# A change to a kernel

A Trainium2 kernel in raw Bass. Each change is traced through the code before it is run; then its result is given, and at the end why.

## The inputs

From the reference program:

~~~python
kernel_name = 'mk_lm_tower_d1_tok_ids4096_r4_e9ab71'
~~~

The reference program's inputs, by name, type and shape:

~~~text
x: int32 [16, 1024]
L0_tok_wte: float32 [1025, 64]
L0_tok_w1: float32 [1024, 64]
L0_tok_b1: float32 [64]
L0_tok_w2: float32 [64, 1024]
L0_tok_b2: float32 [1024]
L0_ffn_W: float32 [1024, 1024]
L0_ffn_bias: float32 [1024]
L0_ffn_A: float32 [16, 16, 1024]
L0_ffn_Bf: float32 [16, 1024, 16]
L0_ffn_coeffs: float32 [16]
L0_ffn_scales: float32 [16]
~~~

## The kernel

This version passes the check below. Parts that the changes do not touch are left out, as marked.

~~~python
import numpy as np
import concourse.bass as bass
from concourse import mybir
from concourse.alu_op_type import AluOpType as ALU
from contextlib import ExitStack
F32 = mybir.dt.float32
F32R = mybir.dt.float32r
I32 = mybir.dt.int32
U32 = mybir.dt.uint32
ACT = mybir.ActivationFunctionType
AX = mybir.AxisListType
P = 128
NSEQ, T, L = 16, 1024, 1024
E = 64
J = 16
VOCAB = 1024
NT = T // P
NE, R = 16, 16
ER = NE * R
KC = L // P
HALF = T // 2
EPS = 1e-5
GAP = 112.0
TOPK = 6
PAD = J
SPAN = PAD + T
XW = 32
NX = 8
def ge(eng, sem, count):
    if not isinstance(count, int) or count > 0:
        eng.wait_ge(sem, count)
def wait_alone(eng, sem, count, passed):
    eng.wait_ge(sem, count)
    if not isinstance(count, int):
        eng.sem_inc(passed, 1)
def tower_kernel(nc, ids, wte, w1, b1, w2, b2, wT, bias, aT, bfT, coeffs, scales,
                 ident, dft, idft, acf, lags, out, force_general=False):
    ctx = ExitStack()
    with ctx:
        def sb(name, shape, dt=F32):
            return ctx.enter_context(nc.sbuf_tensor(name, shape, dt))
        def ps(name, shape):
            return ctx.enter_context(nc.psum_tensor(name, shape, F32))
        def sem(name):
            return ctx.enter_context(nc.semaphore(name))
        xbar_twice = nc.dram_tensor("xbar_twice", (2 * L,), F32, kind="Internal").ap()
# ... lines 47 to 70 left out
        et_hh = [sb(f"et_hh{p}", [P, SPAN + 8], F32R) for p in range(2)]
        hT = [sb(f"hT{p}", [P, T]) for p in range(2)]
        u_hi = [sb(f"u_hi{p}", [P, T], F32R) for p in range(2)]
        u_lo = [sb(f"u_lo{p}", [P, T], F32R) for p in range(2)]
        xT = [sb(f"xT{p}", [P, NT // 2 * P], F32R) for p in range(2)]
        a_sb = [sb(f"a_sb{p}", [P, NT]) for p in range(2)]
# ... lines 77 to 114 left out
        b_hi, b_lo = w_hi[E:E + 1, :], w_lo[E:E + 1, :]
        bias_hi, bias_lo = u_hi[1][0:1, :], u_lo[1][0:1, :]
        g_hi, g_lo = u_hi[1][96:97, :], u_lo[1][96:97, :]
        def hankel(c):
            tile = (P * c + 512) > L
            return lagged[tile][:, P * c - 512 * tile:P * c - 512 * tile + 512]
# ... lines 121 to 126 left out
        def tiles_of(seq, odd_tiles):
            return seq.rearrange("p (j two n) -> p j two n", two=2, n=P)[:, :, odd_tiles, :]
        def pair_bank(bank, odd_tiles):
            return bank[E * odd_tiles:E * odd_tiles + E, :].rearrange("p (j n) -> p j n", n=P)
        def y_view(hh):
            return (mix_ps, sum_ps)[hh][:, 0:4 * (E + 3)].rearrange("p (j two n) -> p j two n", j=2, two=2)
        def in_pairs(rows):
            if len(rows.shape) == 2:
                return rows.rearrange("p (two j) -> p j two", two=2)
            return rows.rearrange("p (two j) n -> p j two n", two=2)
# ... lines 137 to 139 left out
        wT_in = [sem(f"wT_in{n}") for n in range(KC // 2)]
        zeros_set = sem("zeros_set")
        pads_hi = sem("pads_hi")
        pads_set = sem("pads_set")
        odd_sum_set = sem("odd_sum_set")
        shift_hi_set = sem("shift_hi_set")
        shift_set = sem("shift_set")
        pad_conv_done = sem("pad_conv_done")
        pad_conv_kept = sem("pad_conv_kept")
        w2_sum = sem("w2_sum")
        w2_mean = sem("w2_mean")
        w2_centred = sem("w2_centred")
        w2T_done = sem("w2T_done")
        w2T_kept = sem("w2T_kept")
        ones_set = sem("ones_set")
        blocks_zeroed = sem("blocks_zeroed")
        blocks_set = sem("blocks_set")
        hbar_set = sem("hbar_set")
        mom_done = sem("mom_done")
        mom_kept = sem("mom_kept")
        xbar_step = sem("xbar_step")
        xbar_stored = sem("xbar_stored")
        xa_done = sem("xa_done")
        xa_kept = sem("xa_kept")
        g_done = sem("g_done")
        base_hi_set = sem("base_hi_set")
        base_lo_set = sem("base_lo_set")
        g_hi_set = sem("g_hi_set")
        g_lo_set = sem("g_lo_set")
        row0_in, rows_in = sem("row0_in"), sem("rows_in")
        acf_done = sem("acf_done")
        acf_kept = sem("acf_kept")
        idx_ready = sem("idx_ready")
        rows_gathered = [sem(f"rows_gathered{p}") for p in range(2)]
        et_done = sem("et_done")
        et_hi_kept = sem("et_hi_kept")
        et_lo_kept = sem("et_lo_kept")
        et_top_kept = sem("et_top_kept")
        et_back_kept = sem("et_back_kept")
        conv_done = sem("conv_done")
        odd_kept = sem("odd_kept")
        shifts_added = sem("shifts_added")
        tanh_done = sem("tanh_done")
        h_done = sem("h_done")
        h_ready = sem("h_ready")
        h_saved = sem("h_saved")
        y_done = sem("y_done")
        prod_ready = sem("prod_ready")
        quad_ready = sem("quad_ready")
        var_ready = sem("var_ready")
        cert_step = sem("cert_step")
        scal_step = sem("scal_step")
        u_ready = sem("u_ready")
        x_step = sem("x_step")
        x_ready = sem("x_ready")
        h_hi_kept = sem("h_hi_kept")
        h_lo_kept = sem("h_lo_kept")
        ut_done = sem("ut_done")
        hi_kept = sem("hi_kept")
        lo_kept = sem("lo_kept")
        xt_done = sem("xt_done")
        xt_kept = sem("xt_kept")
        o_done = sem("o_done")
        oa_kept = sem("oa_kept")
        ov_kept = sem("ov_kept")
        stored = [sem(f"stored{q}") for q in range(4)]
        v_dve = sem("v_dve")
        v_pool = sem("v_pool")
        flag_set = sem("flag_set")
        g_pe, g_dve, g_act, g_pool = sem("g_pe"), sem("g_dve"), sem("g_act"), sem("g_pool")
        g_link = sem("g_link")
        pool_passed, sp_passed, dve_passed = (
            sem(f"{eng}_passed") for eng in ("pool", "sp", "dve"))
        g_table_in, g_stored = sem("g_table_in"), sem("g_stored")
        out_pairs = out.rearrange("s (q i p) o -> (s q) p i o", i=2, p=P)
        out_tiles = out.rearrange("s (i p) o -> (s i) p o", p=P)
        FIRST = 4
        def in_step(k, g, u):
            return isinstance(g, int) and 2 * g + u == k
        def steps(eng, step, after_step0, after_step1):
            for k in range(FIRST):
                step(k // 2, k % 2, True, k >= 1, k >= 2)
                if k == 0:
                    after_step0()
                if k == 1:
                    after_step1()
            with eng.Fori(FIRST // 2, NSEQ // 2) as g:
                step(g, 0, True, True, True)
                step(g, 1, True, True, True)
            for k in range(NSEQ, NSEQ + 2):
                step(k // 2, k % 2, False, k <= NSEQ, True)
        block = ctx.enter_context(nc.Block())
        @block.sync
        def _(sp):
            def load_wT(c):
                sp.dma_start(wT_sb[:, c:c + 2, :], wT[P * c:P * (c + 2), :].rearrange("(c p) n -> p c n", p=P)).then_inc(wT_in[c // 2], 16)
            def row_in(n, row):
                sp.dma_start(extra[n:n + 1, :].bitcast(F32), row.bitcast(F32)).then_inc(row0_in, 16)
            sp.dma_start(ids_sb[:, :], ids).then_inc(ids_in, 16)
            sp.dma_start(w2c[0:E, :], w2).then_inc(w2_in, 16)
            sp.dma_start(ident_sb[:, :], ident).then_inc(consts_in, 16)
            for half in range(2):
                sp.dma_start(w1_ld[E * half:E * half + E], w1.rearrange("(j e) n -> e j n", e=E)).then_inc(w1_in, 16)
            load_wT(0)
            sp.dma_start(aT_sb[:, :, :], aT.rearrange("(c p) n -> p c n", p=P)).then_inc(aT_in, 16)
            sp.wait_ge(rows_gathered[0], 16 * NT)
            for c in range(2, KC, 2):
                load_wT(c)
            sp.dma_start(bfT_sb[:, :, :], bfT.rearrange("(c p) n -> p c n", p=P)).then_inc(bfT_in, 16)
            sp.wait_ge(mom_kept, 5)
            for n in range(2):
                sp.dma_start(xbar_twice[L * n:L * (n + 1)].rearrange("(c p) -> c p", p=P), xbar_rows.bitcast(F32)).then_inc(xbar_stored, 16)
            sp.wait_ge(xbar_stored, 32)
            for n in range(2):
                width = L - P * n
# ... lines 255 to 265 left out
            for i in range(1, 4):
                sp.dma_start(extra[XW * i:XW * i + NX, :].bitcast(F32), extra[0:NX, :].bitcast(F32)).then_inc(rows_in, 16)
            def step(g, u, front, mid, back):
                if back:
                    c = 2 * (g - 1) + u
                    last = not front and not mid
                    for q in range(3 if last else 4):
                        sp.wait_ge(oa_kept, NT * c + 2 * q + 2)
# ... lines 274 to 295 left out
                        sp.wait_ge(used, count)
                        dst, rows = (table[:, 0, :], src) if n == 2 else (table, src.rearrange("(c p) n -> p c n", p=P))
                        sp.dma_start(dst, rows).then_inc(g_table_in, 16)
                        wait_alone(sp, g_table_in, 96 * t + 16 * n + 16, sp_passed)
                    sp.wait_ge(g_dve, 10 * t + 10)
                    sp.dma_start(out_tiles[bass.ds(t, 1)].rearrange("a p o -> (a p) o"), g_hT[:, :]).then_inc(g_stored, 16)
                    wait_alone(sp, g_stored, 16 * t + 16, sp_passed)
        @block.gpsimd
        def _(pool):
            def gather(s, p, uses):
                ge(pool, et_done, uses)
                pool.tensor_copy(idx_now[p][:, :], ids_sb[:, bass.ds(NT * s, NT)]).then_inc(idx_ready, 1)
                wait_alone(pool, idx_ready, s + 1, pool_passed)
            def gather_rows(p, i):
                pool.indirect_dma_start(
                    gathered[p][:, i, :], None, wte,
                    bass.IndirectOffsetOnAxis(ap=idx_now[p][:, i:i + 1].bitcast(U32), axis=0),
                ).then_inc(rows_gathered[p], 16)
            pool.memset(x_row[:, :, :, :].bitcast(F32), 0.0)
            pool.memset(minus_half[:, :], -0.5)
            pool.memset(g_ones[:, :], 1.0)
            pool.memset(cert_max[:, :], -3.0e38)
            pool.memset(h_row[:, :, E:E + 1], 2.0).then_inc(zeros_set, 1)
            pool.wait_ge(zeros_set, 1)
            pool.memset(x_row[:, :, :, 0:2].bitcast(F32), 1.0).then_inc(zeros_set, 1)
            pool.wait_ge(ids_in, 16)
            gather(0, 0, 0)
            for i in range(NT):
                gather_rows(0, i)
            def step(g, u, front, mid, back, last=False):
                a, b = 2 * g + u, 2 * g + u - 1
                more = front and not last
                if more:
                    gather(a + 1, 1 - u, a)
                    for i in range(NT if in_step(1, g, u) else 3):
                        gather_rows(1 - u, i)
                if mid:
                    pb = 1 - u
                    wait_alone(pool, var_ready, b + 1, pool_passed)
                    pool.tensor_scalar(var_eps[:, :], var[:, :], 1.0, EPS, ALU.mult, ALU.add).then_inc(scal_step, 1)
                    wait_alone(pool, scal_step, 7 * b + 1, pool_passed)
                    pool.tensor_tensor(inv_std[:, :], var_eps[:, :], minus_half[:, :], ALU.pow).then_inc(scal_step, 1)
                    wait_alone(pool, scal_step, 7 * b + 2, pool_passed)
                    pool.tensor_scalar(a_sb[pb][:, :], inv_std[:, :], 1.0, None, ALU.add).then_inc(scal_step, 1)
                    wait_alone(pool, scal_step, 7 * b + 3, pool_passed)
                    pool.tensor_tensor(a_sq[:, :], a_sb[pb][:, :], a_sb[pb][:, :], ALU.mult).then_inc(scal_step, 1)
                    wait_alone(pool, scal_step, 7 * b + 4, pool_passed)
                    pool.tensor_tensor(var2[:, :], a_sq[:, :], var[:, :], ALU.mult).then_inc(scal_step, 1)
                    wait_alone(pool, scal_step, 7 * b + 5, pool_passed)
                    pool.tensor_scalar(var2_eps[:, :], var2[:, :], 1.0, EPS, ALU.mult, ALU.add).then_inc(scal_step, 1)
                    wait_alone(pool, scal_step, 7 * b + 6, pool_passed)
                    pool.tensor_tensor(beta[:, :], var2_eps[:, :], minus_half[:, :], ALU.pow).then_inc(scal_step, 1)
                    if in_step(1, g, u):
                        pool.wait_ge(g_done, 1)
                    pool.wait_ge(h_ready, b + 1)
                    pool.tensor_copy(h_all[:, bass.ds(NT * E * b, NT * E)].rearrange("p (i e) -> p i e", i=NT),
                                     h_row[:, :, 0:E]).then_inc(h_saved, 1)
                if more and not in_step(1, g, u):
                    for i in range(3, NT):
                        gather_rows(1 - u, i)
            for k in range(FIRST):
                step(k // 2, k % 2, True, k >= 1, k >= 2)
            with pool.Fori(FIRST // 2, NSEQ // 2 - 1) as g:
                step(g, 0, True, True, True)
                step(g, 1, True, True, True)
            for k in range(NSEQ - 2, NSEQ + 2):
                step(k // 2, k % 2, k < NSEQ, k <= NSEQ, True, last=k == NSEQ - 1)
            pool.wait_ge(v_dve, 1)
            pool.partition_all_reduce(verdict[:, 4:5], verdict[:, 3:4], P, bass.bass_isa.ReduceOp.max).then_inc(v_pool, 1)
            pool.wait_ge(flag_set, 1)
            need = pool.value_load(flag[0:1, 0:1], min_val=0, max_val=1)
            with pool.If(need != 0):
                with pool.Fori(0, NSEQ * NT) as t:
                    for n in range(2):
                        pool.wait_ge(g_dve, 10 * t + (2, 7)[n])
                        pool.tensor_tensor(g_row[:, 4 * n + 1:4 * n + 2], g_row[:, 4 * n:4 * n + 1],
                                           minus_half[:, 0:1], ALU.pow).then_inc(g_pool, 1)
        @block.scalar
        def _(act):
            act.dma_start(w2c[E:E + 1, :], b2).then_inc(w2_in, 16)
            for half in range(2):
                act.dma_start(b1_col[E * half:E * half + E, :], b1).then_inc(b1_in, 16)
            act.dma_start(pad_col[:, :], wte[VOCAB:VOCAB + 1, :].rearrange("a e -> e a")).then_inc(pad_in, 16)
            act.dma_start(bias_row[:, :], bias).then_inc(bias_in, 16)
            act.dma_start(er_ld[:, 0:2], coeffs).then_inc(small_in, 16)
            act.dma_start(er_ld[:, 2:4], scales).then_inc(small_in, 16)
            act.wait_ge(b1_in, 32)
            nc.scalar.activation(hbar[0:E, :], b1_col[0:E, 0:1].to_broadcast([E, P]), ACT.Tanh).then_inc(hbar_set, 1)
            act.wait_ge(w2T_done, 1)
            for n, bank in enumerate((sum_ps, mix_ps)):
                nc.scalar.copy(w2cT[:, 4 * n:4 * n + 4, :],
                               bank[:, 0:4 * (E + 1)].rearrange("p (c n) -> p c n", c=4)).then_inc(w2T_kept, 1)
            act.wait_ge(w1_in, 32)
            nc.scalar.copy(shift_hi[:, :, :], w1_ld).then_inc(shift_hi_set, 1)
            nc.scalar.copy(w_hi[0:E + 1, :], w2c[:, :]).then_inc(base_hi_set, 1)
            act.wait_ge(bias_in, 16)
            nc.scalar.copy(bias_hi, bias_row[:, :]).then_inc(base_hi_set, 1)
            act.wait_ge(pad_conv_done, 1)
            nc.scalar.copy(odd[0:E, 0:1], conv_ps[0:E, 0:1]).then_inc(pad_conv_kept, 1)
            def tile_out(c, pc, i):
                q = i // 2
                if i % 2 == 0:
                    ge(act, stored[q], 16 * c)
                act.wait_ge(o_done, NT * c + i + 1)
                nc.scalar.activation(obuf[:, q, i % 2, 0:512], o_ps[:, 2 * (i % 2), :], ACT.Identity,
                                     bias=mean_sb[pc][:, i:i + 1], scale=a_sb[pc][:, i:i + 1]).then_inc(oa_kept, 1)
            def step(g, u, front, mid, back):
                a, b, c = 2 * g + u, 2 * g + u - 1, 2 * (g - 1) + u
                pb = 1 - u
                def keep_et_hi():
                    act.wait_ge(et_done, a + 1)
                    for odd_tiles in range(2):
                        nc.scalar.copy(tiles_of(et_hl[u][0:E, PAD:SPAN], odd_tiles),
                                       pair_bank(et_ps, odd_tiles)).then_inc(et_hi_kept, 1)
                def keep_et_back():
                    act.wait_ge(et_hi_kept, 2 * a + 2)
                    nc.scalar.copy(et_hh[u][E:P, PAD + 8:PAD + 8 + T], et_hl[u][0:E, PAD:SPAN].bitcast(F32)).then_inc(et_back_kept, 1)
                def keep_odd(hh):
                    act.wait_ge(conv_done, 2 * a + hh + 1)
                    ge(act, shifts_added, 2 * a + hh)
                    n = HALF - hh
                    nc.scalar.copy(odd[0:E, HALF * hh + 1:HALF * hh + 1 + n], conv_ps[E:P, 0:n]).then_inc(odd_kept, 1)
                def take_tanh(hh):
                    act.wait_ge(shifts_added, 2 * a + hh + 1)
                    rows = slice(E * hh, E * (hh + 1))
                    nc.scalar.activation(hT[u][rows, 0:HALF], hT[u][rows, 0:HALF], ACT.Tanh,
                                         bias=b1_col[rows, 0:1]).then_inc(tanh_done, 1)
                def keep_h_rows():
                    act.wait_ge(h_done, b + 1)
                    ge(act, h_saved, b)
                    nc.scalar.copy(in_pairs(h_row[:, :, 0:E]),
                                   sum_ps[:, :].rearrange("p (j two e) -> p j two e", two=2, e=E)).then_inc(h_ready, 1)
                if back:
                    tile_out(c, u, 0)
                if mid and not in_step(1, g, u):
                    keep_h_rows()
                if front:
# ... lines 433 to 439 left out
                if back:
                    tile_out(c, u, 2)
                    tile_out(c, u, 3)
                if mid:
                    act.wait_ge(tanh_done, 2 * b + 2)
                    nc.scalar.copy(u_hi[pb][0:E, 0:HALF], hT[pb][0:E, 0:HALF])
                    nc.scalar.copy(hT[pb][E:P, HALF:T].bitcast(F32R), hT[pb][E:P, 0:HALF])
                    nc.scalar.copy(u_hi[pb][0:E, HALF:T], hT[pb][E:P, 0:HALF]).then_inc(h_hi_kept, 1)
                if in_step(1, g, u):
                    act.wait_ge(row0_in, 16 * 5)
# ... lines 450 to 462 left out
                if front and not in_step(1, g, u):
                    keep_odd(1)
                if mid:
                    act.wait_ge(ut_done, b + 1)
                    for odd_tiles in range(2):
                        nc.scalar.copy(tiles_of(u_hi[pb][E:P, :], odd_tiles), pair_bank(sum_ps, odd_tiles)).then_inc(hi_kept, 1)
                    act.wait_ge(xt_done, b + 1)
                    nc.scalar.copy(xT[pb][:, :], et_ps[:, :]).then_inc(xt_kept, 1)
                if in_step(1, g, u):
                    keep_odd(1)
# ... lines 473 to 481 left out
            with act.If(need != 0):
                with act.Fori(0, NSEQ * NT) as t:
                    act.wait_ge(g_pe, 11 * t + 1)
                    nc.scalar.copy(g_hT[0:E + 1, 0:P], mix_ps[0:E + 1, 0:P]).then_inc(g_act, 1)
                    act.wait_ge(g_pe, 11 * t + 3)
                    nc.scalar.copy(hT[1][:, :], o_ps[:, 2:4, :].rearrange("p a n -> p (a n)")).then_inc(g_act, 1)
                    act.wait_ge(g_pe, 11 * t + 4)
                    spec = gathered[0][:, :, :].rearrange("p i n -> p (i n)")
# ... lines 490 to 495 left out
                    act.wait_ge(g_pe, 11 * t + 6)
                    nc.scalar.copy(hT[1][:, :], o_ps[:, 2:4, :].rearrange("p a n -> p (a n)")).then_inc(g_act, 1)
                    act.wait_ge(g_pe, 11 * t + 7)
                    nc.scalar.copy(gathered[1][:, :, :].rearrange("p i n -> p (i n)"),
                                   o_ps[:, 0:2, :].rearrange("p a n -> p (a n)")).then_inc(g_act, 1)
                    act.wait_ge(g_pe, 11 * t + 9)
                    nc.scalar.copy(hT[1][:, :], o_ps[:, 2:4, :].rearrange("p a n -> p (a n)")).then_inc(g_act, 1)
        @block.vector
        def _(dve):
# ... lines 505 to 510 left out
            dve.wait_ge(w2_mean, 1)
            nc.vector.tensor_scalar(w2c[:, :], w2c[:, :], w2mean[:, 0:1], None, ALU.subtract).then_inc(w2_centred, 1)
            dve.wait_ge(w1_in, 32)
            nc.vector.tensor_reduce(odd_sum[:, :], w1_ld[0:E].rearrange("p (j two) n -> p two n j", two=2)[:, 1], AX.X,
# ... lines 515 to 521 left out
            for p in range(2):
                nc.vector.tensor_tensor(et_hl[p][E:P, 0:PAD], pad_col[:, 0:1].to_broadcast([E, PAD]),
                                        et_hl[p][0:E, 0:PAD].bitcast(F32), ALU.subtract).then_inc(pads_set, 1)
            dve.wait_ge(mom_done, 1)
            nc.vector.tensor_copy(moments[:, E + 1:E + 2], w2mean[:, :])
# ... lines 527 to 531 left out
            for half in range(2):
                rows, js = slice(E * half, E * half + E), slice(J // 2 * half, J // 2 * (half + 1))
                nc.vector.tensor_tensor(shift_lo[rows, :, :], w1_ld[rows, js, :], shift_hi[rows, js, :].bitcast(F32),
                                        ALU.subtract).then_inc(shift_set, 1)
            dve.wait_ge(mom_done, 3)
            nc.vector.tensor_copy(last_moments[:, :], o_ps[:, 2, P + 1:P + 4])
# ... lines 538 to 551 left out
            def tile_out(c, pc, i):
                q = i // 2
                if i % 2 == 0:
                    ge(dve, stored[q], 16 * c)
                dve.wait_ge(o_done, NT * c + i + 1)
                nc.vector.tensor_scalar(obuf[:, q, i % 2, 512:L], o_ps[:, 2 * (i % 2) + 1, :], a_sb[pc][:, i:i + 1],
                                        mean_sb[pc][:, i:i + 1], ALU.mult, ALU.add).then_inc(ov_kept, 1)
            def keep_xbar_rows():
                dve.wait_ge(mom_done, 5)
                nc.vector.tensor_copy(xbar_rows, o_ps[0:KC, 2, 2 * P:3 * P]).then_inc(mom_kept, 1)
            def keep_xa():
                dve.wait_ge(small_in, 32)
                nc.vector.tensor_tensor(er_w[:, :], er_ld[:, 0:2], er_ld[:, 2:4], ALU.mult).then_inc(xa_kept, 1)
                dve.wait_ge(xa_done, 1)
                nc.vector.tensor_copy(xa_sb, sum_ps[0:E + 1, 0:ER]).then_inc(xa_kept, 1)
            def least_gap():
                dve.wait_ge(acf_done, 1)
                nc.vector.reduce_max(verdict[0:1, 1:2], o_ps[0:1, 2, :], AX.X).then_inc(acf_kept, 1)
                dve.wait_ge(acf_kept, 1)
                nc.vector.scalar_tensor_tensor(verdict[0:1, 2:3], o_ps[0:1, 3, 0:1], 1.0 - 1.0 / 512, verdict[0:1, 1:2],
                                               ALU.mult, ALU.subtract).then_inc(acf_kept, 1)
            def base_lo_halves():
                dve.wait_ge(base_hi_set, 2)
                nc.vector.tensor_tensor(w_lo[0:E + 1, :], w2c[:, :], w_hi[0:E + 1, :].bitcast(F32), ALU.subtract).then_inc(base_lo_set, 1)
                nc.vector.tensor_tensor(bias_lo, bias_row[:, :], bias_hi.bitcast(F32), ALU.subtract).then_inc(base_lo_set, 1)
            gw = o_ps[0:E, 0:2, :].rearrange("p a n -> p (a n)")
            gb = o_ps[E:E + 1, 0:2, :].rearrange("p a n -> p (a n)")
            def g_lo_halves():
                dve.wait_ge(row0_in, 16 * 5)
                dve.wait_ge(g_hi_set, 1)
                nc.vector.tensor_tensor(w_lo[E:P, :], gw, w_hi[E:P, :].bitcast(F32), ALU.subtract).then_inc(g_lo_set, 1)
                dve.wait_ge(g_hi_set, 2)
                nc.vector.tensor_tensor(g_lo, gb, g_hi.bitcast(F32), ALU.subtract).then_inc(g_lo_set, 1)
            def give_verdict():
                dve.wait_ge(v_pool, 1)
                nc.vector.scalar_tensor_tensor(verdict[0:1, 5:6], verdict[0:1, 0:1], 4.0 * L, verdict[0:1, 4:5], ALU.mult,
                                               ALU.add).then_inc(v_dve, 1)
                dve.wait_ge(v_dve, 2)
                nc.vector.tensor_scalar(verdict[0:1, 6:7], verdict[0:1, 2:3], 0.98, -2 * GAP * EPS, ALU.mult,
                                        ALU.add).then_inc(v_dve, 1)
                dve.wait_ge(v_dve, 3)
                nc.vector.tensor_tensor(verdict[0:1, 7:8], verdict[0:1, 5:6], verdict[0:1, 6:7], ALU.is_le).then_inc(v_dve, 1)
                dve.wait_ge(v_dve, 4)
                scale, shift = (0.0, 1.0) if force_general else (-1.0, 1.0)
                nc.vector.tensor_scalar(flag[:, :], verdict[0:1, 7:8], scale, shift, ALU.mult, ALU.add).then_inc(flag_set, 1)
            def step(g, u, front, mid, back):
                a, b, c = 2 * g + u, 2 * g + u - 1, 2 * (g - 1) + u
                pb = 1 - u
                if not front and not mid:
                    dve.wait_ge(cert_step, 3 * NSEQ)
                    nc.vector.reduce_max(verdict[:, 3:4], cert_max[:, :], AX.X).then_inc(v_dve, 1)
                def keep_et_lo():
                    for odd_tiles in range(2):
                        dve.wait_ge(et_hi_kept, 2 * a + odd_tiles + 1)
                        hi, lo = (tiles_of(et_hl[u][r:r + E, PAD:SPAN], odd_tiles) for r in (0, E))
                        nc.vector.tensor_tensor(lo, pair_bank(et_ps, odd_tiles), hi.bitcast(F32), ALU.subtract).then_inc(et_lo_kept, 1)
                def keep_et_top():
                    dve.wait_ge(et_hi_kept, 2 * a + 2)
                    nc.vector.tensor_copy(et_hh[u][0:E, PAD:SPAN], et_hl[u][0:E, PAD:SPAN].bitcast(F32)).then_inc(et_top_kept, 1)
                def add_shifts(hh):
                    dve.wait_ge(odd_kept, 2 * a + hh + 1)
                    cols = slice(HALF * hh, HALF * (hh + 1))
                    nc.vector.tensor_tensor(hT[u][E * hh:E * hh + E, 0:HALF], conv_ps[0:E, :], odd[0:E, cols],
                                            ALU.add).then_inc(shifts_added, 1)
                def variance(hh):
                    dve.wait_ge(h_ready, b + 1)
                    dve.wait_ge(y_done, 2 * b + hh + 1)
                    y, pairs = y_view(hh), slice(2 * hh, 2 * hh + 2)
                    products = prod[:, 4 * hh:4 * hh + 4, :].rearrange("p (j two) n -> p j two n", two=2)
                    nc.vector.tensor_tensor(products, y[:, :, :, 0:E + 1], in_pairs(h_row)[:, pairs], ALU.mult).then_inc(prod_ready, 1)
                    nc.vector.tensor_scalar(in_pairs(mean_sb[pb][:, :])[:, pairs], y[:, :, :, E + 1], last_moments[:, 1:2],
                                            None, ALU.add)
                    nc.vector.tensor_scalar(in_pairs(lin[:, :])[:, pairs], y[:, :, :, E + 2], last_moments[:, 2:3], None, ALU.add)
                    dve.wait_ge(prod_ready, 2 * b + hh + 1)
                    nc.vector.tensor_reduce(in_pairs(quad[:, :])[:, pairs], products, AX.X, ALU.add).then_inc(quad_ready, 1)
                def both(col):
                    return col[:, :].unsqueeze(2).to_broadcast([P, NT, 2])
                def scale_h():
                    dve.wait_ge(scal_step, 7 * b + 7)
                    nc.vector.tensor_tensor(bh_row, h_row[:, :, 0:E],
                                            beta[:, :].unsqueeze(2).to_broadcast([P, NT, E]), ALU.mult).then_inc(u_ready, 1)
                    nc.vector.reciprocal(inv_a[:, :], a_sb[pb][:, :]).then_inc(x_step, 1)
                    nc.vector.tensor_copy(x_row[:, :, :, 2:4], both(beta).unsqueeze(3).to_broadcast([P, NT, 2, 2])).then_inc(x_step, 1)
                    dve.wait_ge(x_step, 3 * b + 1)
                    nc.vector.tensor_copy(x_row[:, :, :, 5:7], both(inv_a).unsqueeze(3).to_broadcast([P, NT, 2, 2])).then_inc(x_step, 1)
                    dve.wait_ge(x_step, 3 * b + 2)
                    nc.vector.tensor_tensor(x_row[:, :, :, 4], both(beta), x_row[:, :, :, 2].bitcast(F32), ALU.subtract)
                    dve.wait_ge(x_step, 3 * b + 3)
                    nc.vector.tensor_tensor(x_row[:, :, :, 7], both(inv_a), x_row[:, :, :, 5].bitcast(F32),
                                            ALU.subtract).then_inc(x_ready, 1)
                if back:
                    tile_out(c, u, 0)
                if mid and not in_step(1, g, u):
                    variance(0)
                if front and (not back or in_step(1, g, u)):
                    keep_et_lo()
                if back:
                    tile_out(c, u, 1)
                if mid and in_step(1, g, u):
                    variance(0)
                if mid:
                    variance(1)
                    dve.wait_ge(quad_ready, 2 * b + 2)
                    nc.vector.tensor_scalar(var[:, :], quad[:, :], last_moments[:, 0:1], None, ALU.add).then_inc(var_ready, 1)
                if front and back:
                    keep_et_lo()
                if front:
                    keep_et_top()
                if in_step(0, g, u):
                    keep_xa()
                    keep_xbar_rows()
                    base_lo_halves()
                if back:
                    tile_out(c, u, 2)
                if back:
                    tile_out(c, u, 3)
                if mid:
                    dve.wait_ge(var_ready, b + 1)
                    nc.vector.tensor_scalar(cert[:, :], var[:, :], 2 * GAP + 4 * L, None, ALU.mult).then_inc(cert_step, 1)
                    dve.wait_ge(cert_step, 3 * b + 1)
                    nc.vector.scalar_tensor_tensor(cert[:, :], lin[:, :], -8.0 * L, cert[:, :], ALU.mult,
                                                   ALU.add).then_inc(cert_step, 1)
                    dve.wait_ge(cert_step, 3 * b + 2)
                    nc.vector.tensor_tensor(cert_max[:, :], cert_max[:, :], cert[:, :], ALU.max).then_inc(cert_step, 1)
                if mid:
                    dve.wait_ge(h_hi_kept, b + 1)
                    nc.vector.tensor_tensor(u_lo[pb][0:E, 0:HALF], hT[pb][0:E, 0:HALF], u_hi[pb][0:E, 0:HALF].bitcast(F32), ALU.subtract)
                    nc.vector.tensor_tensor(u_lo[pb][0:E, HALF:T], hT[pb][E:P, 0:HALF], hT[pb][E:P, HALF:T],
                                            ALU.subtract).then_inc(h_lo_kept, 1)
                if in_step(1, g, u):
                    g_lo_halves()
                    scale_h()
                if front:
                    add_shifts(0)
                if back:
                    tile_out(c, u, 4)
                if not front and not mid:
                    give_verdict()
                if back:
                    tile_out(c, u, 5)
                if mid and not in_step(1, g, u):
                    scale_h()
                if back and not front:
                    tile_out(c, u, 6)
                if front and not in_step(1, g, u):
                    add_shifts(1)
                if mid:
                    for odd_tiles in range(2):
                        dve.wait_ge(hi_kept, 2 * b + odd_tiles + 1)
                        nc.vector.tensor_tensor(tiles_of(u_lo[pb][E:P, :], odd_tiles), pair_bank(sum_ps, odd_tiles),
                                                tiles_of(u_hi[pb][E:P, :], odd_tiles).bitcast(F32), ALU.subtract).then_inc(lo_kept, 1)
                if in_step(1, g, u):
                    add_shifts(1)
                    least_gap()
                if back and front:
                    tile_out(c, u, 6)
                if back:
                    tile_out(c, u, 7)
            def after_step0():
                dve.wait_ge(xa_kept, 1)
                dve.wait_ge(xa_done, 2)
                for n in range(2):
                    nc.vector.tensor_scalar(xaT_sb[:, n, :], mix_ps[:, (E + 1) * n:(E + 1) * (n + 1)], er_w[:, n:n + 1],
                                            None, ALU.mult).then_inc(xa_kept, 1)
            steps(dve, step, after_step0, lambda: None)
            dve.wait_ge(flag_set, 1)
            need = dve.value_load(flag[0:1, 0:1], min_val=0, max_val=1)
            with dve.If(need != 0):
                ab0, ab1 = hT[0][:, :], hT[1][:, :]
                rows = u_rows[:, 0:L]
                spec_x, spec_w = (gathered[n][:, :, :].rearrange("p i n -> p (i n)") for n in range(2))
                left, right = (o_ps[:, n:n + 2, :].rearrange("p a n -> p (a n)") for n in (0, 2))
                lag_row = obuf[:, 0, 0, :]
                LINKS = 26
                with dve.Fori(0, NSEQ * NT) as t:
                    count = [0]
                    def link(ins):
                        count[0] += 1
                        ins.then_inc(g_link, 1)
                        wait_alone(dve, g_link, LINKS * t + count[0], dve_passed)
                    def variance_eps(src, col):
                        for n in range(2):
                            last = nc.vector.bn_stats(g_stats[:, 6 * n:6 * n + 6], src[:, 512 * n:512 * (n + 1)])
                        link(last)
                        link(nc.vector.bn_aggr(g_mv[:, :], g_stats[:, :]))
                        nc.vector.tensor_scalar(g_row[:, col:col + 1], g_mv[:, 1:2], EPS, None, ALU.add).then_inc(g_dve, 1)
# ... lines 738 to 743 left out
                    dve.wait_ge(g_pool, 2 * t + 1)
                    nc.vector.tensor_scalar(ab0, left, g_mv[:, 0:1], g_row[:, 1:2], ALU.subtract, ALU.mult).then_inc(g_dve, 1)
                    dve.wait_ge(g_pe, 11 * t + 5)
                    link(nc.vector.tensor_copy(ab0, right))
# ... lines 748 to 771 left out
                    nc.vector.tensor_tensor(ab0[:, 0:h_], ab0[:, 0:h_], left[:, 0:h_], ALU.add)
                    link(nc.vector.tensor_tensor(ab0[:, h_:L], ab0[:, h_:L], left[:, h_:L], ALU.subtract))
                    nc.vector.tensor_tensor(ab0[0:1, 0:P], xc[0:1, 0:P], wc[0:1, 0:P], ALU.mult)
                    nc.vector.tensor_tensor(ab0[0:1, h_:h_ + P], xs[0:1, 0:P], ws[0:1, 0:P], ALU.mult).then_inc(g_dve, 1)
# ... lines 776 to 778 left out
                    dve.wait_ge(g_pool, 2 * t + 2)
                    nc.vector.tensor_scalar(ab0, rows, g_mv[:, 0:1], g_row[:, 5:6], ALU.subtract, ALU.mult).then_inc(g_dve, 1)
                    dve.wait_ge(g_pe, 11 * t + 10)
                    for n in range(2):
# ... lines 783 to 790 left out
        def _(pe):
# ... lines 792 to 798 left out
            def weight_product(c, halves):
                if c % 2 == 0:
                    pe.wait_ge(wT_in[c // 2], 16)
                for n in halves:
                    mm(o_ps[0:E + 1, n, :], w2cT[:, c, :], wT_sb[:, c, 512 * n:512 * (n + 1)], start=(c == 0), stop=False)
            def xa_product(first, end):
                pe.wait_ge(aT_in, 16)
                for c in range(first, end):
                    last = mm(sum_ps[0:E + 1, 0:ER], w2cT[:, c, :], aT_sb[:, c, :], start=(c == 0), stop=(c == KC - 1))
                return last
            pe.wait_ge(w2T_kept, 2)
            for c in range(KC):
                last = mm(o_ps[0:E + 1, 2, 0:E + 1], w2cT[:, c, :], w2cT[:, c, :], start=(c == 0), stop=(c == KC - 1))
            last.then_inc(mom_done, 1)
            weight_product(0, (0,))
            pe.wait_ge(mom_kept, 1)
            pe.wait_ge(hbar_set, 1)
            pe.wait_ge(ones_set, 1)
            mm(o_ps[0:E + 1, 3, P:P + 1], moments[:, 0:E + 1], hbar[:, 0:1], start=True, stop=True).then_inc(mom_done, 1)
            weight_product(0, (1,))
            pe.wait_ge(mom_kept, 2)
            mm(o_ps[:, 2, P:P + 1], hbar[:, :], moments[:, E + 2:E + 3], start=True, stop=True)
            mm(o_ps[:, 2, P + 1:P + 4], hbar[E:E + 1, :], moments[E:E + 1, E:E + 3], start=True, stop=True).then_inc(mom_done, 1)
            tr(o_ps[:, 3, 0:E + 1], hbar[:, :], ident_sb[0:E + 1, 0:E + 1]).then_inc(mom_done, 1)
            pe.wait_ge(odd_sum_set, 1)
            pe.wait_ge(pad_in, 16)
            mm(conv_ps[0:E, 0:1], odd_sum[:, :], pad_col[:, :], start=True, stop=True).then_inc(pad_conv_done, 1)
            xa_product(0, KC // 2)
            def xbar_by_rows():
                pe.wait_ge(mom_kept, 4)
                tr(o_ps[0:KC, 2, 2 * P:3 * P], xbar_col[:, :], ident_sb[:, :]).then_inc(mom_done, 1)
            def xa_by_columns():
                pe.wait_ge(xa_kept, 2)
                for n in range(2):
                    last = tr(mix_ps[:, (E + 1) * n:(E + 1) * (n + 1)], xa_sb[:, P * n:P * (n + 1)], ident_sb[0:E + 1, 0:E + 1])
                last.then_inc(xa_done, 1)
            def low_rank_products():
                pe.wait_ge(bfT_in, 16)
                for e in range(2):
                    for n in range(2):
                        last = mm(o_ps[0:E + 1, n, :], xaT_sb[:, e, :], bfT_sb[:, e, 512 * n:512 * (n + 1)], start=False, stop=(e == 1))
                last.then_inc(g_done, 1)
            def xbar_correlation():
                pe.wait_ge(hankel_in, 32)
                pe.wait_ge(xbar_step, 2)
                for c in range(KC):
                    mm(o_ps[0:1, 2, :], xbar_col_r[:, c:c + 1], hankel(c), start=(c == 0), stop=(c == KC - 1))
                for c in range(KC):
                    last = mm(o_ps[0:1, 3, 0:1], xbar_col[:, c:c + 1], xbar_col[:, c:c + 1], start=(c == 0), stop=(c == KC - 1))
                last.then_inc(acf_done, 1)
            def step(g, u, front, mid, back):
                a, b, c = 2 * g + u, 2 * g + u - 1, 2 * (g - 1) + u
                pb = 1 - u
                def main_products(i):
                    cols = slice(P * i, P * (i + 1))
                    factors = ((u_hi[u][:, cols], w_hi), (u_lo[u][:, cols], w_hi), (u_hi[u][:, cols], w_lo))
                    for n in range(2):
                        for f, (lhsT, rhs) in enumerate(factors):
                            last = mm(o_ps[:, 2 * (i % 2) + n, :], lhsT, rhs[:, 512 * n:512 * (n + 1)],
                                      start=(i % 2 == 0 and f == 0), stop=(i % 2 == 1 and f == len(factors) - 1))
                    return last
                def even_tile(q):
                    if q == 0:
                        pe.wait_ge(h_hi_kept, c + 1)
                        pe.wait_ge(h_lo_kept, c + 1)
                        pe.wait_ge(hi_kept, 2 * c + 2)
                        pe.wait_ge(lo_kept, 2 * c + 2)
                        pe.wait_ge(xt_kept, c + 1)
                    ge(pe, oa_kept, NT * c + 2 * q - 1)
                    ge(pe, ov_kept, NT * c + 2 * q - 1)
                    main_products(2 * q)
                def four_rank_terms(q):
                    if q == 0 and in_step(2, g, u):
                        pe.wait_ge(rows_in, 48)
                        pe.wait_ge(acf_kept, 2)
                    ge(pe, oa_kept, NT * c + 2 * q)
                    ge(pe, ov_kept, NT * c + 2 * q)
                    for k in range(4):
                        rows = slice(XW * k, XW * k + NX)
                        ins = mm(o_ps[:, k, :], xT[u][rows, P * q:P * (q + 1)], extra[rows, 512 * (k % 2):512 * (k % 2 + 1)],
                                 start=(k >= 2), stop=(k < 2))
                        if k == 1:
                            ins.then_inc(o_done, 1)
                def odd_tile(q):
                    main_products(2 * q + 1).then_inc(o_done, 1)
                def transpose_scaled():
                    pe.wait_ge(u_ready, b + 1)
                    for j in range(NT // 2):
                        last = tr(sum_ps[:, P * j:P * (j + 1)], bh_row[:, 2 * j:2 * j + 2, :].rearrange("p i e -> p (i e)"),
                                  ident_sb[:, :])
                    last.then_inc(ut_done, 1)
                    pe.wait_ge(x_ready, b + 1)
                    ge(pe, et_lo_kept, 2 * (a + front))
                    for q in range(NT // 2):
                        last = tr(et_ps[:, P * q:P * (q + 1)],
                                  x_row[:, 2 * q:2 * q + 2, :, :].bitcast(F32).rearrange("p i d x -> p (i d x)"), ident_sb[:, :])
                    last.then_inc(xt_done, 1)
                def transpose_rows():
                    pe.wait_ge(rows_gathered[u], 16 * NT * (g + 1))
                    ge(pe, et_lo_kept, 2 * a)
                    ge(pe, xt_kept, a - 1)
                    for j in range(NT // 2):
                        last = tr(et_ps[:, P * j:P * (j + 1)],
                                  gathered[u][:, 2 * j:2 * j + 2, :].rearrange("p i e -> p (i e)"), ident_sb[:, :])
                    last.then_inc(et_done, 1)
                def transpose_h():
                    ge(pe, hi_kept, 2 * b)
                    ge(pe, lo_kept, 2 * b)
                    pe.wait_ge(tanh_done, 2 * b + 2)
                    for j in range(NT // 2):
                        last = tr(sum_ps[:, P * j:P * (j + 1)], hT[pb][:, P * j:P * (j + 1)], ident_sb[:, :])
                    last.then_inc(h_done, 1)
                def moments_of(hh):
                    if hh == 0 and in_step(1, g, u):
                        pe.wait_ge(xa_kept, 4)
                    if hh == 1:
                        pe.wait_ge(h_ready, b + 1)
                    bank, width = (mix_ps, sum_ps)[hh], 2 * (E + 3)
                    for n in range(2):
                        col = P * (2 * hh + n)
                        last = mm(bank[:, width * n:width * (n + 1)], hT[pb][:, col:col + P], moments_two[:, :], start=True, stop=True)
                    last.then_inc(y_done, 1)
                def conv_half(hh):
# ... lines 922 to 927 left out
                    ge(pe, shifts_added, 2 * a + hh)
                    col = PAD + HALF * hh
                    for m in range(J // 2):
                        mm(conv_ps[:, :], shift_hi[:, 2 * m:2 * m + 2, :], et_hl[u][:, col - 2 * m:col - 2 * m + HALF],
                           start=(m == 0), stop=False)
                    if hh == 0:
                        pe.wait_ge(et_top_kept, a + 1)
                        pe.wait_ge(et_back_kept, a + 1)
                    for m in range(J // 4):
                        last = mm(conv_ps[:, :], shift_lo[:, 2 * m:2 * m + 2, :], et_hh[u][:, col - 2 * m:col - 2 * m + HALF],
                                  start=False, stop=(m == J // 4 - 1))
                    last.then_inc(conv_done, 1)
# ... lines 940 to 964 left out
                if back:
                    even_tile(0)
                    four_rank_terms(0)
                if mid:
                    transpose_h()
                    moments_of(0)
                if front:
                    transpose_rows()
                if back:
                    odd_tile(0)
                if mid:
                    moments_of(1)
                if back:
# ... lines 978 to 989 left out
                if front:
                    conv_half(1)
                if mid:
                    transpose_scaled()
                if back and front:
# ... lines 995 to 998 left out
            def after_step1():
                pe.wait_ge(g_hi_set, 2)
                pe.wait_ge(g_lo_set, 2)
# ... lines 1002 to 1005 left out
            with pe.If(need != 0):
                ab0, ab1 = hT[0][:, :], hT[1][:, :]
                spec_w = gathered[1][:, :, :].rearrange("p i n -> p (i n)")
                left, right = (o_ps[:, n:n + 2, :].rearrange("p a n -> p (a n)") for n in (0, 2))
                table = obuf[:, :, :, :].rearrange("p a b n -> p (a b) n")
                def transpose_all():
                    for c in range(KC):
                        last = tr(right[:, P * c:P * (c + 1)], ab0[:, P * c:P * (c + 1)], ident_sb[:, :])
                    last.then_inc(g_pe, 1)
                def spectrum():
                    for m in range(KC):
                        for c in range(KC):
                            last = mm(left[:, P * m:P * (m + 1)], table[:, c, P * m:P * (m + 1)], ab1[:, P * c:P * (c + 1)],
                                      start=(c == 0), stop=(c == KC - 1))
                    last.then_inc(g_pe, 1)
                def rows_from(dst, lhsT):
                    for n in range(2):
                        for c in range(KC):
                            last = mm(dst[:, 512 * n:512 * (n + 1)], lhsT[:, P * c:P * (c + 1)], table[:, c, 512 * n:512 * (n + 1)],
                                      start=(c == 0), stop=(c == KC - 1))
                    last.then_inc(g_pe, 1)
# ... lines 1027 to 1067 left out
def kernel(**inputs):
# ... lines 1069 to 1081 left out
    arrays = {
# ... lines 1083 to 1093 left out
        "lags": np.tile(np.arange(L, dtype=np.float32), (P, 1)),
# ... lines 1095 to 1097 left out
    args = {n: nc.dram_tensor(f"in_{n}", v.shape, mybir.dt.from_np(v.dtype), kind="ExternalInput").ap()
            for n, v in arrays.items()}
    out = nc.dram_tensor("out", (NSEQ, T, L), F32, kind="ExternalOutput").ap()
# ... lines 1101 to 1104 left out
~~~

## The check

Each version is built for the chip and then run in the instruction-level simulator with its race detector on. The run must end, and the outputs must be finite and agree with the reference within bounds. A version can fail by a data race, a semaphore race, a deadlock, NaN or inf, wrong values, a read of memory that it has not written, or a refusal by the build. The simulator fills memory that was never written with NaN and refuses most reads of bytes that still belong to an earlier tile. The race detector takes semaphore waits and drains, with what follows from them, as order. Queue order serves between TensorE's matmuls and transposes, except in the row-tile case below; on another engine it does not order a compute instruction's write after an earlier compute instruction's read, whatever the distance. It also counts as data races, when nothing orders them, two engines on one PSUM bank and 32-partition quadrant, reads included; two matmuls from different row tiles of one tiling mode into one bank and quadrant; and two Pool instructions in which different Q7 cores both read or both write the same 16 partitions, the cores being counted from each operand's start partition. A wait on an engine's compute instruction covers its earlier compute instructions. Most reads of SBUF or PSUM bytes last written under another tensor's name are refused, padding included.

## Change 1, to the kernel above

~~~diff
--- before.py
+++ after.py
@@ -194,6 +194,7 @@
         x_ready = sem("x_ready")
         h_hi_kept = sem("h_hi_kept")
         h_lo_kept = sem("h_lo_kept")
+        h_left_kept = sem("h_left_kept")
         ut_done = sem("ut_done")
         hi_kept = sem("hi_kept")
         lo_kept = sem("lo_kept")
@@ -350,6 +351,9 @@
                     pool.wait_ge(h_ready, b + 1)
                     pool.tensor_copy(h_all[:, bass.ds(NT * E * b, NT * E)].rearrange("p (i e) -> p i e", i=NT),
                                      h_row[:, :, 0:E]).then_inc(h_saved, 1)
+                    wait_alone(pool, h_hi_kept, b + 1, pool_passed)
+                    pool.tensor_tensor(u_lo[pb][0:E, 0:HALF], hT[pb][0:E, 0:HALF], u_hi[pb][0:E, 0:HALF].bitcast(F32),
+                                       ALU.subtract).then_inc(h_left_kept, 1)
                 if more and not in_step(1, g, u):
                     for i in range(3, NT):
                         gather_rows(1 - u, i)
@@ -675,7 +679,6 @@
                     nc.vector.tensor_tensor(cert_max[:, :], cert_max[:, :], cert[:, :], ALU.max).then_inc(cert_step, 1)
                 if mid:
                     dve.wait_ge(h_hi_kept, b + 1)
-                    nc.vector.tensor_tensor(u_lo[pb][0:E, 0:HALF], hT[pb][0:E, 0:HALF], u_hi[pb][0:E, 0:HALF].bitcast(F32), ALU.subtract)
                     nc.vector.tensor_tensor(u_lo[pb][0:E, HALF:T], hT[pb][E:P, 0:HALF], hT[pb][E:P, HALF:T],
                                             ALU.subtract).then_inc(h_lo_kept, 1)
                 if in_step(1, g, u):
@@ -861,6 +864,7 @@
                     if q == 0:
                         pe.wait_ge(h_hi_kept, c + 1)
                         pe.wait_ge(h_lo_kept, c + 1)
+                        pe.wait_ge(h_left_kept, c + 1)
                         pe.wait_ge(hi_kept, 2 * c + 2)
                         pe.wait_ge(lo_kept, 2 * c + 2)
                         pe.wait_ge(xt_kept, c + 1)
~~~

### Trace

1. Hunks in order.
 - A new semaphore `h_left_kept`.
 - Pool, in `mid` after the `h_all` copy: `wait_alone(pool, h_hi_kept, b + 1, pool_passed)`, then a subtract reading `hT[pb][0:E, 0:HALF]` and `u_hi[pb][0:E, 0:HALF]`, writing `u_lo[pb][0:E, 0:HALF]`, incrementing `h_left_kept`.
 - Vector: the same subtract removed; its wait and the right-half subtract stay.
 - PE, `even_tile(0)`: a wait for `h_left_kept` at `c + 1`.

2. Operand legality. All three operands are SBUF, start at partition 0, and have shape [64, 512]. The Trainium skill (GPSIMD Engine Reference) bars Pool only from PSUM and gives core k its own 16 partitions, so cores 0 to 3 work on rows 0 to 63 in every operand. The neighbouring Pool copy also starts at partition 0, so no core crosses another's rows. The output dtype is float32r. The printed Pool code writes `x_row` through `bitcast(F32)` only, and the Trainium skill does not say whether Pool may write float32r. This remains a small risk with no printed line against it.

3. Are the inputs complete? Act waits `tanh_done` at 2b+2, copies the left half into `u_hi[pb]`, and the third copy increments `h_hi_kept`. Waiting for that covers the earlier copy. For b=0, value 1; b=7, value 8; b=15, value 16. Tanh results are covered by Act's own wait. The removed line on Vector had the same sources.

4. Does PE see the new bytes? The step with c=0 is a=2; it waits `h_left_kept` at 1, produced by Pool in step a=1. For c=15 in step 17, the value is 16, produced by Pool in step 16, where `mid` is true (`k <= NSEQ`). One increment per b and one PE wait per c: 16 of each. `main_products` reads `u_lo[u]` after the wait.

5. May Pool overwrite `u_lo[pb]` while PE still reads sequence b-2? Take b=2, step 3, pb=0. PE reads `u_lo[0]` for c=0 in step 2. Act's visible tiles in step 2 wait `o_done`, but tiles 4 to 7 lie in left-out lines; `oa_kept` must reach NT per sequence for SP and PE, so Act handles all eight. The last wait is `o_done` at 8, after the last `odd_tile`. Act's `h_hi_kept` 3 follows in step 3, and Act itself overwrites `u_hi[0]` there. Pool inherits that order.

6. Who now holds back writers of what Pool reads? `add_shifts(0)` writes `hT[u][0:E, 0:HALF]` for a=b+2. With b=0, that is step 2. Vector waits `odd_kept` 5, Act's `keep_odd(0)` waits `conv_done` 5, and PE's conv matmuls for a=2 come behind `even_tile(0)` in the same step, which waits `h_left_kept` at 1. The call to `conv_half(0)` is left out, but `even_tile(0)` opens the visible sequence. The chain holds the same way in a middle step (b=7, step 9, value 8). Act's rewrite of `u_hi[pb]` at b+2 comes after `o_done` for c=b, whose products followed the same PE wait.

7. Aliases. `bias_lo` is `u_lo[1][0:1, :]`. Pool first writes it at b=1, step 2. Act waits `row0_in` at 80 in step 1, before `h_hi_kept` 2, so the five first row DMAs are done; which rows they carry is left out. `g_lo` sits in row 96, outside rows 0 to 63. For `u_lo[0]` at step 1, Pool has also waited `g_done` 1 ahead of this point, and `shifts_added` carries Vector's earlier set-up reads. Other views of these tensors are in left-out lines.

8. Can Pool's new wait close a cycle? In step a, Pool stops for `h_hi_kept` = a before gathering rows 3 to 7 of sequence a+1. Act reaches that increment in its step a, needing rows of sequence a (gathered in Pool step a-1), `h_saved` at b, and tiles of c. Those tiles need `h_left_kept` at a-1, from Pool step a-1, which needed only Act step a-1. Every edge points backwards. Step 1 gathers all rows first, so it is freer still.

9. Semaphores: `h_left_kept` has a single producer and is never cleared. `wait_alone` with a register count adds a `pool_passed` increment as its neighbours do; in the unrolled steps it adds none.

10. The fallback path writes `hT[0]` from Vector. Vector has waited `v_pool`, incremented by Pool behind all sixteen subtracts, and `flag_set` follows. The columns left to Vector (`HALF:T`) are disjoint from Pool's.

11. Weighing. The riskiest new access is Pool's read of `hT[pb]` against the next `add_shifts(0)`; `pe.wait_ge(h_left_kept, c + 1)` ahead of the convolution closes it. No fault follows from the printed lines. The float32r output on Pool and hidden aliases are the residue. The arithmetic is the same subtraction, so the forecast is a pass.

Verdict before the run: it passes the check (chance of passing: 84 in 100).

### Result

The version passed the check. It also gave the right result on a Trainium2 chip.

## Why change 1 passed

A near version failed with a data race:

~~~text
RaceCondition: Serialization hazard (Pool instruction with Q7 core 4 reading SBUF partitions 64-79 then Pool instruction with Q7 core 0 reading SBUF partitions 64-79): the earlier instruction completes at semaphore $148 >= 256 and engine Pool has only waited for $148 >= 128 when the current instruction issues; two Q7 cores both reading, or both writing, the same 16 SBUF partitions at the same time can corrupt data and hang the Pool engine (seen on trn2 hardware). Make the Pool engine wait for the earlier instruction's completion before it issues the current one.
Earlier instruction:
[cut]
~~~

From that version to this one:

~~~diff
--- before.py
+++ after.py
@@ -195,4 +195,5 @@
         h_hi_kept = sem("h_hi_kept")
         h_lo_kept = sem("h_lo_kept")
+        h_left_kept = sem("h_left_kept")
         ut_done = sem("ut_done")
         hi_kept = sem("hi_kept")
@@ -351,9 +352,7 @@
                     pool.tensor_copy(h_all[:, bass.ds(NT * E * b, NT * E)].rearrange("p (i e) -> p i e", i=NT),
                                      h_row[:, :, 0:E]).then_inc(h_saved, 1)
-                    wait_alone(pool, h_saved, b + 1, pool_passed)
                     wait_alone(pool, h_hi_kept, b + 1, pool_passed)
-                    pool.tensor_tensor(u_lo[pb][0:E, 0:HALF], hT[pb][0:E, 0:HALF], u_hi[pb][0:E, 0:HALF].bitcast(F32), ALU.subtract)
-                    pool.tensor_tensor(u_lo[pb][0:E, HALF:T], hT[pb][E:P, 0:HALF], hT[pb][E:P, HALF:T],
-                                       ALU.subtract).then_inc(h_lo_kept, 1)
+                    pool.tensor_tensor(u_lo[pb][0:E, 0:HALF], hT[pb][0:E, 0:HALF], u_hi[pb][0:E, 0:HALF].bitcast(F32),
+                                       ALU.subtract).then_inc(h_left_kept, 1)
                 if more and not in_step(1, g, u):
                     for i in range(3, NT):
@@ -679,4 +678,8 @@
                     dve.wait_ge(cert_step, 3 * b + 2)
                     nc.vector.tensor_tensor(cert_max[:, :], cert_max[:, :], cert[:, :], ALU.max).then_inc(cert_step, 1)
+                if mid:
+                    dve.wait_ge(h_hi_kept, b + 1)
+                    nc.vector.tensor_tensor(u_lo[pb][0:E, HALF:T], hT[pb][E:P, 0:HALF], hT[pb][E:P, HALF:T],
+                                            ALU.subtract).then_inc(h_lo_kept, 1)
                 if in_step(1, g, u):
                     g_lo_halves()
@@ -862,4 +865,5 @@
                         pe.wait_ge(h_hi_kept, c + 1)
                         pe.wait_ge(h_lo_kept, c + 1)
+                        pe.wait_ge(h_left_kept, c + 1)
                         pe.wait_ge(hi_kept, 2 * c + 2)
                         pe.wait_ge(lo_kept, 2 * c + 2)
~~~

The riskiest point is the row range Pool now reads. The rule comes from the message: two Q7 cores must not both read the same 16 partitions in unordered Pool instructions, with cores counted from each operand's start partition.

The near version had Pool read `hT[pb][E:P, 0:HALF]`, which starts at partition 64, so core 0 reads partitions 64-79. A full-height Pool operand starting at 0 gives those partitions to core 4.

The message cuts off the pair. The earlier instruction is likely a row gather reading `idx_now`. Each sequence adds 16 × 8 = 128 to `rows_gathered[p]`, and in step 1 Pool issues all eight gathers of sequence 2, taking `rows_gathered[0]` from 128 to 256 before the subtract. The near version's wait on `h_saved` orders the `h_all` copy but not these gathers.

This version keeps only `pool.tensor_tensor(u_lo[pb][0:E, 0:HALF], hT[pb][0:E, 0:HALF], ...)`. Every operand starts at 0, so cores 0 to 3 stay on partitions 0-63, the same ones they serve in a full-height operand, even with gathers in flight. The half starting at 64 is back on Vector. `pe.wait_ge(h_left_kept, c + 1)` makes PE wait for Pool's half.

The trace in hindsight. The forecast was right. Step 2 decided it: all operands start at partition 0 and "no core crosses another's rows". It compared only the neighbouring `h_all` copy and did not weigh the outstanding gathers, though the start-0 argument covers them too. No step that the verdict rests on proved false. Step 8 says too much with "needed only Act step a-1": before its subtract in that step Pool also waits for `var_ready` from Vector and, while it still gathers, for `et_done` from PE. These waits were there before the change and close no cycle. The counts recompute: sixteen increments, `odd_kept` 5 for a=2, value 8 at step 9. Steps 5, 6 and 7 rested partly on left-out lines: tiles 4 to 7, the call of `conv_half(0)`, the rows behind `row0_in` and other views. The result settles the doubt about a float32r output on Pool, and no hidden alias caused a failure in these runs.

To carry over. When an elementwise operation moves to Pool, compare each operand's start partition with every Pool instruction still outstanding, gathers included. A wait for the nearest Pool copy does not order earlier gathers.
